# A change to a kernel

A Trainium2 kernel in raw Bass. Each change is traced through the code before it is run; then its result is given, and at the end why.

## The inputs

From the reference program:

~~~python
kernel_name = 'mk_seq_preln_d1_jaxref_r8_34f60e'
_drawn_inputs = setup_inputs
def setup_inputs(seed: int=0):
    np.random.seed(seed)
    _w = jnp.asarray
    def _L0_attn_setup():
        import jax, jax.numpy as jnp
        import numpy as np
        EPS = 1e-05
        NUM_HEADS = 16
        FEATURE_DIM = 16
        CHUNK = 64
        def _phi(x):
            f = x.shape[-1]
            return (x[..., :, None] * x[..., None, :]).reshape(*x.shape[:-1], f * f)
        key = jax.random.key(seed)
        ks = jax.random.split(key, 5)
        b, l, d = (4, 256, 128)
        h, f = (NUM_HEADS, FEATURE_DIM)
        hd = d // h
        scale = 0.02
        return {'hidden_states': jax.random.normal(ks[0], (b, l, d), jnp.float32), 'Wq': jax.random.normal(ks[1], (d, h * f), jnp.float32) * scale, 'Wk': jax.random.normal(ks[2], (d, h * f), jnp.float32) * scale, 'Wv': jax.random.normal(ks[3], (d, h * hd), jnp.float32) * scale, 'Wo': jax.random.normal(ks[4], (h * hd, d), jnp.float32) * scale}
    _L0_attn_in = _L0_attn_setup()
    def _L0_ffn_setup():
        import jax, jax.numpy as jnp
        import numpy as np
        B, S, D, E, K = (4, 256, 128, 8, 2)
        H = 4 * D
        key = jax.random.key(seed)
        ks = jax.random.split(key, 4)
        sc = lambda n: 1.0 / np.sqrt(n)
        return {'x': jax.random.normal(ks[0], (B, S, D), jnp.float32), 'gate_w': jax.random.normal(ks[1], (D, E), jnp.float32) * sc(D), 'gate_b': jnp.zeros((E,), jnp.float32), 'w1': jax.random.normal(ks[2], (E, D, H), jnp.float32) * sc(D), 'b1': jnp.zeros((E, H), jnp.float32), 'w2': jax.random.normal(ks[3], (E, H, D), jnp.float32) * sc(H), 'b2': jnp.zeros((E, D), jnp.float32)}
    _L0_ffn_in = _L0_ffn_setup()
    _d = {'L0_attn_hidden_states': _L0_attn_in['hidden_states'], 'L0_attn_Wq': _L0_attn_in['Wq'], 'L0_attn_Wk': _L0_attn_in['Wk'], 'L0_attn_Wv': _L0_attn_in['Wv'], 'L0_attn_Wo': _L0_attn_in['Wo'], 'L0_ffn_gate_w': _L0_ffn_in['gate_w'], 'L0_ffn_gate_b': _L0_ffn_in['gate_b'], 'L0_ffn_w1': _L0_ffn_in['w1'], 'L0_ffn_b1': _L0_ffn_in['b1'], 'L0_ffn_w2': _L0_ffn_in['w2'], 'L0_ffn_b2': _L0_ffn_in['b2']}
    _x0 = _d['L0_attn_hidden_states']
    _d['L0_attn_hidden_states'] = jax.random.normal(jax.random.fold_in(jax.random.key(seed), 1), (16, 256, 128), dtype=_x0.dtype)
    del _x0
    return _d
def setup_inputs(seed=0):
    import zlib
    import numpy as np
    out = dict(_drawn_inputs(seed))
    spreads = {'L0_ffn_gate_b': (0.0, 0.1), 'L0_ffn_b1': (0.0, 0.1), 'L0_ffn_b2': (0.0, 0.1)}
    factors = {}
    for name, (base, spread) in spreads.items():
        noise = np.random.default_rng([zlib.crc32(name.encode()), seed]).standard_normal(out[name].shape)
        drawn = base * np.exp(spread * noise) if base else spread * noise
        out[name] = jnp.asarray(drawn.astype(out[name].dtype))
    for name, factor in factors.items():
        out[name] = (out[name] * factor).astype(out[name].dtype)
    return out
~~~

## The kernel

This version passes the check below. Parts that the changes do not touch are left out, as marked.

~~~python
import math
import numpy as np
import concourse.bass as bass
from concourse import mybir
from contextlib import ExitStack
def after(engine, semaphore, count):
    if not (isinstance(count, int) and count <= 0):
        engine.wait_ge(semaphore, count)
def attention_moe_kernel(nc, x, Wq, Wk, Wv, Wo, gate_w, gate_b, w1, b1, w2, b2, out):
    fp32 = mybir.dt.float32
    bf16 = mybir.dt.bfloat16
    i32 = mybir.dt.int32
# ... lines 13 to 15 left out
    NB, L, D = x.shape
    P = 128
    NTK = L // P
    H, F, HD = 16, 16, 8
    E, _, FF = w1.shape
    FC = FF // P
# ... lines 22 to 26 left out
    HG = P // F
    NG = H // HG
    GROUPS = 4
    GH = H // GROUPS
    STRIP = 32
    SUB = 16
    SW = L + P
    PAIR = 2
    NP = NB // PAIR
    PT = PAIR * NTK
    DE = D + E
    ROWW = D + 3
    MEAN, FACTOR, IDCOL = D, D + 1, D + 2
# ... lines 40 to 53 left out
    with ctx:
        def sb(name, shape, dt=fp32):
            return ctx.enter_context(nc.sbuf_tensor(name, shape, dt))
        def sem(name):
            return ctx.enter_context(nc.semaphore(name))
# ... lines 59 to 61 left out
        wo_sb = sb("wo_sb", [P, DE])
        woT = sb("woT", [P, D])
# ... lines 64 to 66 left out
        w2_sb = sb("w2_sb", [P, E * FC * D])
        b1_rows = sb("b1_rows", [E * FC, P])
        b1_sb = sb("b1_sb", [P, E * FC])
        b2_sb = sb("b2_sb", [P, E * D])
        ident = sb("ident", [P, P])
        centre = sb("centre", [P, P])
        before = sb("before", [P, P], bf16)
        ones = sb("ones", [P, P], bf16)
        minus_half = sb("minus_half", [P, PAIR, NTK])
# ... lines 76 to 87 left out
        rows = sb("rows", [P, NB, NTK, ROWW])
        stats1 = sb("stats1", [P, NB, NTK, 6])
        mv1 = sb("mv1", [P, NB, NTK, 2])
        ve1 = sb("ve1", [P, NB, NTK])
        rstd1 = sb("rstd1", [P, NB, NTK])
        std1 = sb("std1", [P, NB, NTK])
        xn = [sb(f"xn{i}", [P, NTK, D]) for i in range(2)]
        xnT = [sb(f"xnT{i}", [P, L]) for i in range(2)]
        q_sb = [sb(f"q_sb{i}", [P, NG * L]) for i in range(2)]
# ... lines 97 to 106 stand in the diff
        rstd2 = sb("rstd2", [P, NB, NTK])
        raw_x = sb("raw_x", [P, NB, NTK, E])
        raw = sb("raw", [P, NB, NTK, E])
        scaled = sb("scaled", [P, PT, E])
# ... lines 111 to 127 left out
        slot_i = sb("slot_i", [P, NB, NTK], i32)
# ... lines 129 to 138 left out
        xw = [sb(f"xw{i}", [P, D]) for i in range(2)]
        xwT = [sb(f"xwT{i}", [P, P]) for i in range(XWT)]
        hT = [sb(f"hT{i}", [P, FF]) for i in range(2)]
        y_sb = [sb(f"y_sb{i}", [P, D]) for i in range(Y)]
        sc = ctx.enter_context(nc.psum_tensor("sc", [P, GH, 512], fp32))
        av, p5, p6, p7 = [ctx.enter_context(nc.psum_tensor(n, [P, 512], fp32)) for n in ("av", "p5", "p6", "p7")]
        projected = p7[:, 0:NTK * DE].rearrange("p (j d) -> p j d", j=NTK)
        counted = p7[:, NTK * DE:NTK * DE + (PT + 1) * E]
        up_bank = [[sc[:, 0, :], sc[:, 1, :]], [sc[:, 2, :], sc[:, 3, :]]]
        xw_bank = p6[:, :]
# ... lines 149 to 154 stand in the diff
        pads_in = sem("pads_in")
        pool_const = sem("pool_const")
        pool_step = sem("pool_step")
        dve_const = sem("dve_const")
        gate_step = sem("gate_step")
        gate_made = sem("gate_made")
# ... lines 161 to 171 left out
        k_ready = sem("k_ready")
        v_done = sem("v_done")
        v_ready = sem("v_ready")
        scored = sem("scored")
        squared = sem("squared")
# ... lines 177 to 186 stand in the diff
        ln2_step = sem("ln2_step")
        ln2_stats = sem("ln2_stats")
        ln2_var = sem("ln2_var")
        ln2_rstd = sem("ln2_rstd")
# ... lines 191 to 195 left out
        prefix_done = sem("prefix_done")
        counts_read = sem("counts_read")
# ... lines 198 to 210 left out
        w1_in = [sem(f"w1_in{i}") for i in range(W1)]
        b1_done = sem("b1_done")
        b1_ready = sem("b1_ready")
        down_done = sem("down_done")
# ... lines 215 to 221 stand in the diff
        PERIODS = range(-1, NB + CORE)
        def of(p, lag):
            return p - lag if 0 <= p - lag < NB else None
        def pair_of(p, lag):
            return (p - lag) // PAIR if 0 <= p - lag < NB and (p - lag) % PAIR == 0 else None
        def ln1_count(b):
            return b + 1 if b < PAIR else b // PAIR + PAIR
        def of_pair(t, k):
            return t[:, PAIR * k:PAIR * k + PAIR]
# ... lines 231 to 245 left out
        def _(sp):
            def load_x(b):
                sp.dma_start(rows[:, b, :, 0:D], x[b].rearrange("(j p) d -> p j d", p=P)).then_inc(x_in[b], 16)
            load_x(0)
            sp.dma_start(wk_sb[:, :], Wk).then_inc(wk_in, 16)
# ... lines 251 to 258 stand in the diff
            for b in range(6, NB):
                load_x(b)
            sp.dma_start(w2_sb[:, :].rearrange("p (e c n) -> p e c n", e=E, c=FC),
                         w2.rearrange("e (c f) n -> f e c n", c=FC)).then_inc(moe_w, 16)
            sp.dma_start(b1_rows[:, :], b1.rearrange("e (c f) -> (e c) f", f=P)).then_inc(moe_w, 16)
            sp.dma_start(b2_sb[:, :], b2.rearrange("e n -> (e n)").partition_broadcast(P)).then_inc(moe_w, 16)
            sp.wait_ge(pool_const, 1)
            regions = region[0:E * REGION, :].rearrange("(e r) w -> e r w", e=E)
            for lo in range(0, REGION, PADDED * P):
                sp.dma_start(regions[:, lo:lo + PADDED * P, :].rearrange("e (p k) w -> p e (k w)", p=P),
                             pad_rows[:, :, :].rearrange("p k w -> p (k w)").unsqueeze(1)
                             .broadcast_to([P, E, PADDED * ROWW])).then_inc(pads_in, 16)
            sp.dma_start(region[E * REGION:E * REGION + P, :], pad_rows[:, 0, :]).then_inc(pads_in, 16)
            def load_w1(t, e):
                after(sp, up_done, t - W1 + 1)
                sp.dma_start(w1_t[t % W1][:, :], w1[bass.ds(e, 1)].rearrange("e d n -> d (e n)")
                             ).then_inc(w1_in[t % W1], 16)
            def load_rows(t, row):
                written(sp, t - XR)
                sp.dma_start(xr[t % XR][:, :], region[bass.ds(row, P), :]).then_inc(xr_in[t % XR], 16)
            e = experts(sp, 0)
            row = loaded(sp, row_i[0][0:1, 0:WAVE], E * REGION)
            for t in range(4):
                load_w1(t, e[t])
            sp.wait_ge(rows_out[0], 16 * EARLY * PT)
# ... lines 284 to 289 left out
            e = e + experts(sp, 1)
            LEAD, SOME = 4, 4
            def places(t):
                t -= WAVE
                return loaded(sp, row_i[1][0:1, t:min(t + SOME, TILES - WAVE)], E * REGION)
            row = row + places(WAVE)
            sp.wait_ge(rows_out[1], 16 * (NP - EARLY) * PT)
# ... lines 297 to 305 left out
            for t in range(TILES - Y, TILES):
                written(sp, t)
        @block.scalar
        def _(act):
            def copy_gate():
                act.wait_ge(gate_step, 1)
                nc.scalar.copy(wv_sb[:, D:DE], av[:, 0:E]).then_inc(gate_made, 1)
                act.wait_ge(gate_step, 2)
                nc.scalar.copy(woT[:, :], p7[:, 0:D]).then_inc(gate_made, 1)
            def copy_gated_output():
                act.wait_ge(gate_step, 3)
                nc.scalar.copy(wo_sb[:, D:DE], av[:, 0:E]).then_inc(gate_made, 1)
            def square(b, g):
                act.wait_ge(scored, GROUPS * b + g + 1)
                after(act, av_done, GROUPS * (b - 1) + g + 1)
                nc.scalar.activation(scores[g][:, :, :, :].rearrange("p c a t -> p c (a t)"), sc[:, :, 0:SW],
                                     ACT.Square, scale=Q_SCALE).then_inc(squared, 1)
            def exponent(k):
                act.wait_ge(shifted_ready, k + 1)
                after(act, onehot_ready, k)
                nc.scalar.activation(expo[:, :, :], shifted[:, :, :], ACT.Exp).then_inc(expo_ready, 1)
            def copy_xnT(b):
                act.wait_ge(tn_done, b + 1)
                after(act, v_done, b - 1)
                nc.scalar.copy(xnT[b % 2][:, :], p6[:, 0:L]).then_inc(xnT_ready, 1)
            def copy_q(b):
# ... lines 332 to 350 stand in the diff
                if core is not None:
                    square(core, 0)
                if core == 0:
                    copy_gated_output()
                if new is not None and new > 0:
# ... lines 356 to 363 stand in the diff
                    copy_xnT(nxt)
                if core is not None:
# ... lines 366 to 373 stand in the diff
                nc.scalar.copy(xwT[t % XWT][:, :], xw_bank[:, 0:P]).then_inc(xwT_ready, 1)
            def normalise(t):
                act.wait_ge(xr_in[t % XR], 16 * (t // XR + 1))
                after(act, xwt_done, t - 1)
                nc.scalar.activation(xw[t % 2][:, :], xr[t % XR][:, 0:D], ACT.Identity, bias=xr[t % XR][:, MEAN:MEAN + 1],
                                     scale=xr[t % XR][:, FACTOR:FACTOR + 1]).then_inc(xw_ready, 1)
            def relu_low(t, e):
                act.wait_ge(up_done, t + 1)
                after(act, down_done, t - 1)
                for c in range(FC // 2):
                    ins = nc.scalar.activation(hT[t % 2][:, c * P:(c + 1) * P], up_bank[t % 2][0][:, c * P:(c + 1) * P],
                                               ACT.Relu, bias=b1_sb[:, bass.ds(e * FC + c, 1)])
                ins.then_inc(hT_low, 1)
            act.wait_ge(b1_done, 1)
            nc.scalar.copy(b1_sb[:, :], xw_bank[:, 0:E * FC]).then_inc(b1_ready, 1)
            e = experts(act, 0)
            normalise(0)
# ... lines 391 to 397 stand in the diff
                relu_low(t, e[t])
                if t + 2 < TILES:
# ... lines 400 to 408 stand in the diff
        @block.gpsimd
        def _(pool):
            nc.gpsimd.memset(ident[:, :], 0.0)
# ... lines 412 to 429 left out
            def mask(b, g):
                pool.wait_ge(squared, GROUPS * b + g + 1)
                nc.gpsimd.affine_select(out=scores[g][:, :, 0:2, :], in_=scores[g][:, :, 0:2, :],
                                        compare_op=ALU.is_ge, fill=0.0, base=0,
                                        pattern=[[0, GH], [0, 2], [1, P]], channel_multiplier=-1).then_inc(masked, 1)
            def norm1_root(n, at):
                pool.wait_ge(ln1_stats, n)
                nc.gpsimd.tensor_scalar_add(ve1[:, at, :], mv1[:, at, :, 1], LN_EPS).then_inc(ln1_var, 1)
                pool.wait_ge(ln1_var, n)
                nc.gpsimd.tensor_tensor(rstd1[:, at, :], ve1[:, at, :], minus_half[:, 0:at.stop - at.start, :],
                                        ALU.pow).then_inc(ln1_rstd, 1)
            def norm2_root(k):
                pool.wait_ge(ln2_stats, PAIR * k + PAIR)
                nc.gpsimd.tensor_scalar_add(of_pair(ve2, k), of_pair(rows, k)[:, :, :, FACTOR],
                                            LN_EPS).then_inc(ln2_var, 1)
                pool.wait_ge(ln2_var, k + 1)
                nc.gpsimd.tensor_tensor(of_pair(rstd2, k), of_pair(ve2, k), minus_half[:, :, :],
                                        ALU.pow).then_inc(ln2_rstd, 1)
            def scatter(b):
                pool.wait_ge(slots_ready, b // PAIR + 1)
                if b == 0:
                    pool.wait_ge(pads_in, PADS)
                for j in range(NTK):
                    nc.gpsimd.indirect_dma_start(
                        out=region, out_offset=bass.IndirectOffsetOnAxis(ap=slot_i[:, b, j:j + 1], axis=0),
                        in_=rows[:, b, j, :], in_offset=None).then_inc(rows_out[b // (PAIR * EARLY)], 16)
            nc.gpsimd.memset(pad_rows[:, :, :], 0.0)
            nc.gpsimd.iota(rows[:, :, :, IDCOL].bitcast(i32), pattern=[[L, NB], [P, NTK]], base=0,
# ... lines 458 to 460 left out
            for b in range(PAIR):
                norm1_root(b + 1, slice(b, b + 1))
# ... lines 463 to 469 left out
            for p in PERIODS:
                core, send, roots1, logits = of(p, CORE), of(p, SEND), pair_of(p, -3), pair_of(p, LOGITS)
                if p == NB:
                    scatter(send)
                    scatter(send + 1)
                    norm2_root(logits)
                if core is not None:
                    mask(core, 0)
                if roots1 is not None and roots1 > 0:
                    norm1_root(ln1_count(PAIR * roots1), slice(PAIR * roots1, PAIR * roots1 + PAIR))
                if core is not None:
                    mask(core, 1)
                if logits is not None and p < NB:
                    norm2_root(logits)
                if core is not None:
                    mask(core, 2)
                if send is not None and p < NB:
# ... lines 487 to 497 stand in the diff
        @block.vector
        def _(dve):
            def norm1_stats(batches, n):
                for b in batches:
                    dve.wait_ge(x_in[b], 16)
                    for j in range(NTK):
                        ins = nc.vector.bn_stats(stats1[:, b, j, :], rows[:, b, j, 0:D])
                ins.then_inc(ln1_step, 1)
                dve.wait_ge(ln1_step, n)
                for b in batches:
                    for j in range(NTK):
                        ins = nc.vector.bn_aggr(mv1[:, b, j, :], stats1[:, b, j, :])
                ins.then_inc(ln1_stats, 1)
            def norm1_apply(b):
                dve.wait_ge(ln1_rstd, ln1_count(b))
                after(dve, tn_done, b - 1)
                for j in range(NTK):
                    ins = nc.vector.tensor_scalar(xn[b % 2][:, j, :], rows[:, b, j, 0:D], mv1[:, b, j, 0:1],
                                                  rstd1[:, b, j:j + 1], ALU.subtract, ALU.mult)
                ins.then_inc(xn_ready, 1)
                nc.vector.tensor_tensor(std1[:, b, :], ve1[:, b, :], rstd1[:, b, :], ALU.mult)
# ... lines 519 to 527 left out
            nc.vector.tensor_scalar_add(centre[:, :], ident[:, :], -1.0 / D).then_inc(dve_const, 1)
            for b in range(PAIR):
                norm1_stats((b,), b + 1)
            norm1_apply(0)
            dve.wait_ge(pool_step, 3)
            nc.vector.tensor_scalar(upto[:, :, :], ties[0:1, :, :].rearrange("p a b -> p b a"), 0.0, None, ALU.is_gt)
            nc.vector.tensor_scalar(tile_row[:, :], tile_i[:, :], float(P), None, ALU.mult)
# ... lines 535 to 538 left out
            for i in range(2):
                for r in range(2):
                    last = nc.vector.memset(v_ext[i][:, :, r, :, SUB * r + HD:SUB * r + HD + 1], 1.0)
            last.then_inc(dve_const, 1)
            dve.wait_ge(dve_const, 5)
            def part_k(b):
                dve.wait_ge(k_done, b + 1)
                after(dve, scored, GROUPS * (b - 1))
                for r in range(2):
                    ins = nc.vector.tensor_scalar(k_sb[b % 2][r][:, :], p5[:, :], parity[:, r:r + 1], None, ALU.mult)
                ins.then_inc(k_ready, 1)
            def place_v(b):
                dve.wait_ge(v_done, b + 1)
                after(dve, av_done, GROUPS * (b - 1))
                for r in range(2):
                    nc.vector.tensor_copy(
                        v_ext[b % 2][:, :, r, :, SUB * r:SUB * r + HD],
                        projected[:, :, 0:D].rearrange("p j (x r d) -> p j x r d", r=2, d=HD)[:, :, :, r, :])
# ... lines 557 to 574 stand in the diff
                dve.wait_ge(v_ready, b + 1)
                nc.vector.tensor_tensor(raw[:, b, :, :], projected[:, :, D:DE], raw_x[:, b, :, :],
                                        ALU.add).then_inc(x2_ready, 1)
            def norm2_stats(b):
                dve.wait_ge(x2_ready, b + 1)
                for j in range(NTK):
                    ins = nc.vector.bn_stats(stats2[:, b, j, :], rows[:, b, j, 0:D])
                ins.then_inc(ln2_step, 1)
                dve.wait_ge(ln2_step, b + 1)
                for j in range(NTK):
                    ins = nc.vector.bn_aggr(rows[:, b, j, MEAN:FACTOR + 1], stats2[:, b, j, :])
                ins.then_inc(ln2_stats, 1)
            def wide(ap):
                return ap.unsqueeze(2).broadcast_to([P, PT, E])
            def shared(ap):
                return ap.unsqueeze(1).broadcast_to([P, PT, E])
            def logits_then(k, n, ins):
                ins.then_inc(logit_step, 1)
                dve.wait_ge(logit_step, 7 * k + n)
            def route_logits(k):
                def then(n, ins):
                    logits_then(k, n, ins)
                dve.wait_ge(ln2_rstd, k + 1)
                then(1, nc.vector.tensor_tensor(scaled[:, :, :], of_pair(raw, k).rearrange("p b j e -> p (b j) e"),
                                                wide(flat(of_pair(rstd2, k))), ALU.mult))
                then(2, nc.vector.tensor_tensor(logit[:, :, :], scaled[:, :, :], shared(gb_sb[:, :]), ALU.add))
                then(3, nc.vector.reduce_max(top[:, :], logit[:, :, :], AX.X))
                after(dve, expo_ready, k)
                nc.vector.tensor_tensor(shifted[:, :, :], logit[:, :, :], wide(top[:, :]),
                                        ALU.subtract).then_inc(shifted_ready, 1)
            def route_ahead(k):
                def then(n, ins):
                    logits_then(k, n, ins)
                then(4, nc.vector.tensor_tensor(gap[:, :, :, :], logit[:, :, :].unsqueeze(2).broadcast_to([P, PT, E, E]),
                                                logit[:, :, :].unsqueeze(3).broadcast_to([P, PT, E, E]), ALU.subtract))
                then(5, nc.vector.tensor_tensor(ahead[:, :, :, :], gap[:, :, :, :],
                                                ties[:, :, :].unsqueeze(1).broadcast_to([P, PT, E, E]), ALU.is_ge))
            def route_best(k):
                def then(n, ins):
                    logits_then(k, n, ins)
                then(6, nc.vector.reduce_sum(rank[:, :, :], ahead[:, :, :, :], AX.X))
                then(7, nc.vector.scalar_tensor_tensor(out=best[:, :, :], in0=rank[:, :, :], scalar=1.5,
                                                       in1=shared(number1[:, :]), op0=ALU.is_lt, op1=ALU.mult))
            def choice_then(k, n, ins):
                ins.then_inc(route_step, 1)
# ... lines 620 to 639 left out
            def route_place(k):
# ... lines 641 to 644 left out
                nc.vector.tensor_tensor(base[:, :], base[:, :], counted[:, PT * E:(PT + 1) * E],
                                        ALU.add).then_inc(counts_read, 1)
            def place_then(k, n, ins):
                ins.then_inc(place_step, 1)
# ... lines 649 to 654 left out
            def route_rows(k):
# ... lines 656 to 663 left out
                nc.vector.scalar_tensor_tensor(out=flat(of_pair(slot_i, k)), in0=chosen[:, :], scalar=float(REGION),
                                               in1=taken[:, 1, :], op0=ALU.mult, op1=ALU.add).then_inc(slots_ready, 1)
            ts = [0]
            def tabled(ins):
                ts[0] += 1
                ins.then_inc(table_step, 1)
                dve.wait_ge(table_step, ts[0])
            def table_parts(bank):
                at, parts = 0, []
# ... lines 673 to 682 left out
            def first_counts(parts):
                ntile, step = parts[0:2]
                dve.wait_ge(counts_read, EARLY)
# ... lines 686 to 690 left out
            def second_counts(parts):
                ntile, step = parts[0:2]
                dve.wait_ge(counts_read, NP)
                tabled(nc.vector.scalar_tensor_tensor(out=ntile_i[:, :], in0=base[0:1, :], scalar=1.0 / P,
                                                      in1=less[:, :], op0=ALU.mult, op1=ALU.add))
                tabled(nc.vector.tensor_copy(ntile, ntile_i[:, :]))
                nc.vector.scalar_tensor_tensor(out=step, in0=ntile, scalar=-float(P), in1=step_b[:, :],
                                               op0=ALU.mult, op1=ALU.add)
            def tiles_before(parts):
                ntile, step, cum = parts[0:3]
                tabled(nc.vector.tensor_tensor(below[:, :, :], upto[:, :, :],
                                               ntile.unsqueeze(1).broadcast_to([1, E, E]), ALU.mult))
                tabled(nc.vector.reduce_sum(cum, below[:, :, :], AX.X))
            def tiles_passed(parts):
                step, cum, tile_e, skipped = parts[1], parts[2], parts[4], parts[5]
                tabled(nc.vector.tensor_tensor(passed[:, :, :], tile_no[:, :].unsqueeze(2).broadcast_to([1, WIDE, E]),
                                               over_tiles(cum), ALU.is_ge))
                nc.vector.reduce_sum(tile_e, passed[:, :, :], AX.X)
                tabled(nc.vector.tensor_tensor(skipped, passed[:, :, :], over_tiles(step), ALU.mult))
            def tiles_packed(parts):
                tile_e, skipped, skip, weighted = parts[4:8]
                nc.vector.reduce_sum(skip, skipped, AX.X)
                tabled(nc.vector.scalar_tensor_tensor(
                    out=weighted, in0=tile_e.rearrange("p (n k) -> p n k", n=WORDS), scalar=float(E - 1),
                    in1=powers[:, :].unsqueeze(1).broadcast_to([1, WORDS, PACK]), op0=ALU.min, op1=ALU.mult))
            def table_done(parts, w, at):
                skip, weighted, packed, t_row = parts[6:10]
                nc.vector.reduce_sum(packed, weighted, AX.X)
                tabled(nc.vector.tensor_tensor(t_row, skip, at[:, :], ALU.add))
                nc.vector.tensor_scalar(row_i[w][:, :], t_row, float(E * REGION), None, ALU.min)
                nc.vector.tensor_copy(expert_i[w][:, :], packed).then_inc(table_ready[w], 1)
            def first_left(parts):
                cum, had, first_b, more = parts[2], parts[3], parts[4][:, 0:1], parts[6][:, 0:E]
                rest = REGION / P + whole(True)
                tabled(nc.vector.tensor_scalar(upto_w[:, 1:E + 1], cum, float(WAVE), None, ALU.min))
                tabled(nc.vector.scalar_tensor_tensor(out=had[:, 0:E], in0=cum, scalar=float(WAVE), in1=upto_w[:, 0:E],
                                                      op0=ALU.min, op1=ALU.subtract))
                nc.vector.memset(had[:, E:E + 1], 0.0)
                nc.vector.tensor_scalar(first_b, had[:, 0:1], float(P), None, ALU.mult)
                tabled(nc.vector.tensor_scalar(less[:, :], had[:, 0:E], -1.0, rest, ALU.mult, ALU.add))
                tabled(nc.vector.tensor_tensor(more, had[:, 1:E + 1], less[:, :], ALU.add))
                nc.vector.tensor_scalar(step_b[:, :], more, float(P), REGION - P * rest, ALU.mult, ALU.add)
                nc.vector.tensor_tensor(tile_row_b[:, :], tile_row[:, :], first_b.broadcast_to([1, WIDE]),
                                        ALU.add).then_inc(left_ready, 1)
            first, second = table_parts(p6), table_parts(p7)
            for p in PERIODS:
                if p == NB:
                    first_counts(first)
                    tiles_before(first)
                    tiles_passed(first)
                    tiles_packed(first)
# ... lines 742 to 769 stand in the diff
                    norm1_stats((PAIR * stats, PAIR * stats + 1), ln1_count(PAIR * stats))
                if logits is not None:
                    if logits == 0:
                        dve.wait_ge(bias_in, 16)
                    route_logits(logits)
                    route_ahead(logits)
                    route_best(logits)
            def relu_high(t, e):
                dve.wait_ge(up_done, t + 1)
                after(dve, down_done, t - 1)
                for c in range(FC // 2, FC):
                    at = (c - FC // 2) * P
                    ins = nc.vector.tensor_scalar(hT[t % 2][:, c * P:(c + 1) * P], up_bank[t % 2][1][:, at:at + P],
                                                  b1_sb[:, bass.ds(e * FC + c, 1)], 0.0, ALU.add, ALU.max)
                ins.then_inc(hT_high, 1)
            def begin_y(t, e):
                written(dve, t - Y)
                nc.vector.tensor_tensor(y_sb[t % Y][:, :], xr[t % XR][:, 0:D], b2_sb[:, bass.ds(e * D, D)],
                                        ALU.add).then_inc(y_begun, 1)
            def end_y(t):
                dve.wait_ge(down_done, t + 1)
                dve.wait_ge(y_begun, t + 1)
                nc.vector.tensor_tensor(y_sb[t % Y][:, :], down_bank[t % 2][:, 0:D], y_sb[t % Y][:, :],
                                        ALU.add).then_inc(y_ready, 1)
# ... lines 794 to 832 stand in the diff
            e = experts(dve, 0)
            dve.wait_ge(b1_ready, 1)
            for t in range(TILES):
# ... lines 836 to 844 left out
        def _(pe):
            def mm(o, l, r, start=True, stop=True):
                return nc.tensor.matmul(o, lhsT=l, rhs=r, start=start, stop=stop)
            def transpose(o, i):
                return nc.tensor.transpose(o, i, ident[:, :])
            def score_group(b, g):
                if g == 0:
                    pe.wait_ge(q_ready, b + 1)
                    pe.wait_ge(k_ready, b + 1)
                after(pe, squared, GROUPS * b + g)
                q, k, at = q_sb[b % 2], k_sb[b % 2][g % 2], (g // 2) * L
                for c in range(GH):
                    strip = slice(STRIP * c, STRIP * (c + 1))
                    mm(sc[:, c, P:SW], k[strip, at:at + P], q[strip, at:at + L])
                for c in range(GH):
                    strip = slice(STRIP * c, STRIP * (c + 1))
                    last = mm(sc[:, c, 0:P], k[strip, at + P:at + L], q[strip, at + P:at + L])
                last.then_inc(scored, 1)
            def weigh(b, g):
                gg, r = g // 2, g % 2
                pe.wait_ge(masked, GROUPS * b + g + 1)
                if g == 0:
                    pe.wait_ge(v_ready, b + 1)
                    after(pe, u_ready, b)
                    if b == 0:
                        pe.wait_ge(gate_made, 3)
                v, half = v_ext[b % 2], gg * L
                for c in range(GH):
                    mm(av[STRIP * c:STRIP * (c + 1), half:half + L], v[:, 0, r, GH * gg + c, :],
                       scores[g][:, c, 1:3, :], start=r == 0, stop=False)
                for c in range(GH):
# ... lines 876 to 889 stand in the diff
                for j in range(NTK):
                    last = transpose(p6[:, j * P:(j + 1) * P], xn[b % 2][:, j, :])
                last.then_inc(tn_done, 1)
            def project_q(b):
                pe.wait_ge(xnT_ready, b + 1)
                for g in range(NG):
# ... lines 896 to 902 stand in the diff
            def project_v(b):
                after(pe, x2_ready, b - 2)
                after(pe, v_ready, b)
# ... lines 906 to 927 stand in the diff
                last.then_inc(prefix_done, 1)
# ... lines 929 to 934 stand in the diff
                mm(av[:, 0:E], woT[:, :], wv_sb[:, D:DE]).then_inc(gate_step, 1)
            pe.wait_ge(dve_const, 2)
            transpose_xn(0)
            pe.wait_ge(wk_in, 16)
            pe.wait_ge(xnT_ready, 1)
            project_k(0)
            pe.wait_ge(attn_w, ATTN_WEIGHTS)
            project_q(0)
            centre_gate()
            for p in PERIODS:
                new, core, late, tail = of(p, 0), of(p, CORE), of(p, LATE), of(p, TAIL)
                nxt, choice = of(p, -1), pair_of(p, CHOICE)
                if core is not None:
                    score_group(core, 0)
# ... lines 949 to 982 stand in the diff
                transpose(xw_bank[:, 0:P], xw[t % 2][:, :]).then_inc(xwt_done, 1)
            def go_up(t):
                pe.wait_ge(w1_in[t % W1], 16 * (t // W1 + 1))
                pe.wait_ge(xwT_ready, t + 1)
                if t == 0:
                    pe.wait_ge(squared, GROUPS * NB)
                after(pe, hT_low, t - 1)
                after(pe, hT_high, t - 1)
                for c in range(FC):
                    at = (c % (FC // 2)) * P
                    last = mm(up_bank[t % 2][c // (FC // 2)][:, at:at + P], w1_t[t % W1][:, c * P:(c + 1) * P],
                              xwT[t % XWT][:, :])
                last.then_inc(up_done, 1)
            def go_down(t, e):
                pe.wait_ge(hT_low, t + 1)
                pe.wait_ge(hT_high, t + 1)
                after(pe, y_ready, t - 1)
# ... lines 1000 to 1006 stand in the diff
                last.then_inc(down_done, 1)
            pe.wait_ge(moe_w, MOE_WEIGHTS)
            pe.wait_ge(left_ready, 1)
            nc.tensor.transpose(xw_bank[:, 0:E * FC], b1_rows[:, :], ident[0:E * FC, 0:E * FC]).then_inc(b1_done, 1)
            project_o(NB - 2)
# ... lines 1012 to 1016 left out
            transpose_xw(1)
            for t in range(TILES):
                go_up(t)
# ... lines 1020 to 1037 stand in the diff
def kernel(**inputs):
    import numpy as _np
    import concourse.bacc as _bacc
    from concourse import mybir as _mybir
# ... lines 1042 to 1053 left out
~~~

## The check

Each version is built for the chip and then run in the instruction-level simulator with its race detector on. The run must end, and the outputs must be finite and agree with the reference within bounds. A version can fail by a data race, a semaphore race, a deadlock, NaN or inf, wrong values, a read of memory that it has not written, or a refusal by the build. The simulator fills memory that was never written with NaN and refuses most reads of bytes that still belong to an earlier tile.

## Change 1, to the kernel above

~~~diff
--- before.py
+++ after.py
@@ -97,10 +97,10 @@
         k_sb = [[sb(f"k_sb{i}{r}", [P, NG * L]) for r in range(2)] for i in range(2)]
         v_ext = [sb(f"v_ext{i}", [P, NTK, 2, H // 2, STRIP]) for i in range(2)]
         scores = [sb(f"scores{g}", [P, GH, 3, P]) for g in range(GROUPS)]
-        u_sb = sb("u_sb", [P, NG * L])
-        den = sb("den", [P, NG * NTK, HG])
-        rden = sb("rden", [P, NG * NTK, HG])
-        o_sb = sb("o_sb", [P, NTK, NG, HG * HD])
+        u_sb = sb("u_sb", [P, NG, L // STRIP, 2, SUB])
+        den = sb("den", [P, NG * L // STRIP, 2])
+        rden = sb("rden", [P, NG * L // STRIP, 2])
+        o_sb = sb("o_sb", [P, L // STRIP, NG, 2, HD])
         oT = sb("oT", [P, L])
         stats2 = sb("stats2", [P, NB, NTK, 6])
         ve2 = sb("ve2", [P, NB, NTK])
@@ -149,6 +149,7 @@
         down_bank = [av[:, :], p5[:, :]]
         wk_in = sem("wk_in")
         attn_w = sem("attn_w")
+        wo_in = sem("wo_in")
         gate_in = sem("gate_in")
         bias_in = sem("bias_in")
         moe_w = sem("moe_w")
@@ -177,10 +178,7 @@
         masked = sem("masked")
         av_done = sem("av_done")
         u_ready = sem("u_ready")
-        tu_done = sem("tu_done")
         den_step = sem("den_step")
-        o_ready = sem("o_ready")
-        to_done = sem("to_done")
         oT_ready = sem("oT_ready")
         wo_done = sem("wo_done")
         x2_ready = sem("x2_ready")
@@ -215,7 +213,7 @@
         y_begun = sem("y_begun")
         y_ready = sem("y_ready")
         y_out = [sem(f"y_out{i}") for i in range(Y)]
-        ATTN_WEIGHTS = 3 * 16
+        ATTN_WEIGHTS = 2 * 16
         MOE_WEIGHTS = 3 * 16
         PADS = (REGION // (PADDED * P) + 1) * 16
         CORE, LATE, TAIL, LOGITS, CHOICE, SEND = 1, 2, 3, 4, 5, 6
@@ -251,8 +249,12 @@
             load_x(1)
             sp.dma_start(wq_sb[:, :], Wq).then_inc(attn_w, 16)
             sp.dma_start(gw_sb[:, :], gate_w).then_inc(gate_in, 16)
-            sp.dma_start(wo_sb[:, 0:D], Wo).then_inc(attn_w, 16)
             sp.dma_start(wv_sb[:, 0:D], Wv).then_inc(attn_w, 16)
+            by_half = Wo.rearrange("(g c x) n -> g c x n", g=NG, x=2 * HD)
+            for c in range(GH):
+                for g in range(NG):
+                    at = STRIP * c + 2 * HD * g
+                    sp.dma_start(wo_sb[at:at + 2 * HD, 0:D], by_half[g, c]).then_inc(wo_in, 16)
             for b in range(2, 6):
                 load_x(b)
             sp.dma_start(gb_sb[:, :], gate_b.partition_broadcast(P)).then_inc(bias_in, 16)
@@ -332,19 +334,11 @@
                 act.wait_ge(q_done, b + 1)
                 after(act, scored, GROUPS * (b - 1))
                 nc.scalar.copy(q_sb[b % 2][:, :], p6[:, :]).then_inc(q_ready, 1)
-            def copy_u(b):
-                act.wait_ge(av_done, GROUPS * (b + 1))
-                after(act, tu_done, b)
-                nc.scalar.copy(u_sb[:, :], av[:, :]).then_inc(u_ready, 1)
-            def copy_oT(b):
-                act.wait_ge(to_done, b + 1)
-                after(act, wo_done, b)
-                nc.scalar.copy(oT[:, :], p7[:, 0:L]).then_inc(oT_ready, 1)
             copy_xnT(0)
             copy_q(0)
             copy_gate()
             for p in PERIODS:
-                new, core, late, nxt = of(p, 0), of(p, CORE), of(p, LATE), of(p, -1)
+                new, core, nxt = of(p, 0), of(p, CORE), of(p, -1)
                 choice = pair_of(p, CHOICE)
                 if choice is not None:
                     exponent(choice)
@@ -356,8 +350,6 @@
                     copy_q(new)
                 if core is not None:
                     square(core, 1)
-                if late is not None:
-                    copy_u(late)
                 if core is not None:
                     square(core, 2)
                 if nxt is not None and nxt > 0:
@@ -366,8 +358,6 @@
                     square(core, 3)
                 if p == NB:
                     exponent(NP - 2)
-                if late is not None:
-                    copy_oT(late)
             def copy_xwT(t):
                 act.wait_ge(xwt_done, t + 1)
                 after(act, up_done, t - XWT + 1)
@@ -391,7 +381,6 @@
             normalise(1)
             copy_xwT(0)
             copy_xwT(1)
-            copy_u(NB - 1)
             normalise(2)
             act.wait_ge(b1_ready, 1)
             for t in range(TILES):
@@ -400,9 +389,7 @@
                     copy_xwT(t + 2)
                 if t + 3 < TILES:
                     normalise(t + 3)
-                if t == 1:
-                    copy_oT(NB - 1)
-                if t == 5:
+                if t == 3:
                     exponent(NP - 1)
                 if t == WAVE - 3:
                     e = e + experts(act, 1)
@@ -487,11 +474,11 @@
                     scatter(send)
                 if core is not None:
                     mask(core, 3)
+            norm2_root(NP - 1)
             scatter(NB - 4)
-            norm2_root(NP - 1)
             scatter(NB - 3)
             for t in range(TILES):
-                if t == 8:
+                if t == 6:
                     scatter(NB - 2)
                     scatter(NB - 1)
                 send_result(t)
@@ -557,18 +544,25 @@
                 nc.vector.tensor_tensor(raw_x[:, b, :, :], projected[:, :, D:DE],
                                         std1[:, b, :].unsqueeze(2).broadcast_to([P, NTK, E]),
                                         ALU.mult).then_inc(v_ready, 1)
+            def spread(b):
+                dve.wait_ge(av_done, GROUPS * (b + 1))
+                nc.vector.transpose(u_sb[:, :, :, :, :].rearrange("p g n r w -> p (g n r w)"), av[:, :]).then_inc(u_ready, 1)
             def divide(b):
-                dve.wait_ge(tu_done, b + 1)
-                heads = p5[:, :].rearrange("p (j h w) -> p j h w", h=HG, w=SUB)
+                dve.wait_ge(u_ready, b + 1)
+                heads = u_sb[:, :, :, :, :].rearrange("p g n r w -> p (g n) r w")
                 nc.vector.tensor_scalar_add(den[:, :, :], heads[:, :, :, HD], ATT_EPS).then_inc(den_step, 1)
-                dve.wait_ge(den_step, 2 * b + 1)
+                dve.wait_ge(den_step, 3 * b + 1)
                 nc.vector.reciprocal(rden[:, :, :], den[:, :, :]).then_inc(den_step, 1)
-                dve.wait_ge(den_step, 2 * b + 2)
-                after(dve, to_done, b)
-                nc.vector.tensor_tensor(o_sb[:, :, :, :].rearrange("p j g (h d) -> p (j g) h d", d=HD),
-                                        heads[:, :, :, 0:HD],
-                                        rden[:, :, :].unsqueeze(3).broadcast_to([P, NG * NTK, HG, HD]),
-                                        ALU.mult).then_inc(o_ready, 1)
+                dve.wait_ge(den_step, 3 * b + 2)
+                for g in range(NG):
+                    half = slice(g * (L // STRIP), (g + 1) * (L // STRIP))
+                    ins = nc.vector.tensor_tensor(o_sb[:, :, g, :, :], heads[:, half, :, 0:HD],
+                                                  rden[:, half, :].unsqueeze(3).broadcast_to([P, L // STRIP, 2, HD]),
+                                                  ALU.mult)
+                ins.then_inc(den_step, 1)
+                dve.wait_ge(den_step, 3 * b + 3)
+                after(dve, wo_done, b)
+                nc.vector.transpose(oT[:, :], o_sb[:, :, :, :, :].rearrange("p n g r d -> p (n g r d)")).then_inc(oT_ready, 1)
             def residual(b):
                 dve.wait_ge(wo_done, b + 1)
                 nc.vector.tensor_tensor(rows[:, b, :, 0:D], projected[:, :, 0:D], rows[:, b, :, 0:D], ALU.add)
@@ -742,28 +736,27 @@
                     table_done(first, 0, tile_row)
                 new, late, tail, nxt = of(p, 0), of(p, LATE), of(p, TAIL), of(p, -1)
                 stats, logits, choice = pair_of(p, -4), pair_of(p, LOGITS), pair_of(p, CHOICE)
+                if tail is not None:
+                    residual(tail)
+                    norm2_stats(tail)
                 if choice is not None:
                     route_sum(choice)
                     route_score(choice)
                     route_onehot(choice)
+                if nxt is not None and nxt > 0:
+                    norm1_apply(nxt)
+                if late is not None:
+                    spread(late)
+                    divide(late)
+                if p == NB:
+                    first_left(first)
                 if new is not None:
                     part_k(new)
-                if tail is not None:
-                    residual(tail)
-                    norm2_stats(tail)
-                if p == NB:
-                    first_left(first)
-                if nxt is not None and nxt > 0:
-                    norm1_apply(nxt)
-                if new is not None:
                     place_v(new)
                 if p == 0:
                     norm1_stats((2, 3), ln1_count(2))
                 if choice is not None:
                     route_place(choice)
-                if late is not None:
-                    divide(late)
-                if choice is not None:
                     route_taken(choice)
                     route_rows(choice)
                 if stats is not None:
@@ -794,39 +787,39 @@
             def late_piece(t):
                 k = NP - 1
                 if t == 0:
-                    divide(NB - 1)
+                    residual(NB - 1)
+                    norm2_stats(NB - 1)
+                if t == 1:
                     route_place(k - 1)
                     route_taken(k - 1)
-                if t == 1:
+                if t == 2:
                     route_rows(k - 1)
-                if t == 2:
-                    residual(NB - 1)
-                    norm2_stats(NB - 1)
+                    route_logits(k)
+                if t == 3:
+                    route_ahead(k)
                 if t == 4:
-                    route_logits(k)
-                if t == 5:
-                    route_ahead(k)
-                if t == 6:
                     route_best(k)
                     route_sum(k)
-                if t == 7:
+                if t == 5:
                     route_score(k)
                     route_onehot(k)
-                if t == 8:
+                if t == 6:
                     route_place(k)
                     route_taken(k)
-                if t == 9:
+                if t == 7:
                     route_rows(k)
                     second_counts(second)
-                if t == 10:
+                if t == 8:
                     dve.wait_ge(left_ready, 1)
                     tiles_before(second)
                     tiles_passed(second)
-                if t == 11:
+                if t == 9:
                     tiles_packed(second)
                     table_done(second, 1, tile_row_b)
+            residual(NB - 2)
             route_sum(NP - 2)
-            residual(NB - 2)
+            spread(NB - 1)
+            divide(NB - 1)
             route_score(NP - 2)
             route_onehot(NP - 2)
             norm2_stats(NB - 2)
@@ -876,14 +869,6 @@
                     last = mm(av[STRIP * c:STRIP * (c + 1), half + P:half + L], v[:, 1, r, GH * gg + c, :],
                               scores[g][:, c, 0, :], start=False, stop=r == 1)
                 last.then_inc(av_done, 1)
-            def transpose_u(b):
-                pe.wait_ge(u_ready, b + 1)
-                after(pe, k_ready, min(b + 3, NB))
-                for g in range(NG):
-                    for j in range(NTK):
-                        c = j * NG + g
-                        last = transpose(p5[:, c * P:(c + 1) * P], u_sb[:, g * L + j * P:g * L + (j + 1) * P])
-                last.then_inc(tu_done, 1)
             def transpose_xn(b):
                 pe.wait_ge(xn_ready, b + 1)
                 after(pe, q_ready, b)
@@ -896,7 +881,7 @@
                     last = mm(p6[:, g * L:(g + 1) * L], wq_sb[:, g * P:(g + 1) * P], xnT[b % 2][:, :])
                 last.then_inc(q_done, 1)
             def project_k(b):
-                after(pe, o_ready, b - 2)
+                after(pe, k_ready, b)
                 for g in range(NG):
                     last = mm(p5[:, g * L:(g + 1) * L], wk_sb[:, g * P:(g + 1) * P], xnT[b % 2][:, :])
                 last.then_inc(k_done, 1)
@@ -906,22 +891,19 @@
                 for j in range(NTK):
                     last = mm(projected[:, j, :], xnT[b % 2][:, j * P:(j + 1) * P], wv_sb[:, :])
                 last.then_inc(v_done, 1)
-            def transpose_o(b):
-                pe.wait_ge(o_ready, b + 1)
+            def project_o(b):
+                pe.wait_ge(oT_ready, b + 1)
                 after(pe, x2_ready, b)
                 after(pe, v_ready, min(b + 3, NB))
-                after(pe, counts_read, (b + LATE - CHOICE) // PAIR + 1)
-                for j in range(NTK):
-                    last = transpose(p7[:, j * P:(j + 1) * P], o_sb[:, j, :, :].rearrange("p g n -> p (g n)"))
-                last.then_inc(to_done, 1)
-            def project_o(b):
-                pe.wait_ge(oT_ready, b + 1)
+                after(pe, counts_read, min((b + LATE - CHOICE) // PAIR, NP - 3) + 1)
+                if b == 0:
+                    pe.wait_ge(gate_made, 3)
                 for j in range(NTK):
                     last = mm(projected[:, j, :], oT[:, j * P:(j + 1) * P], wo_sb[:, :])
                 last.then_inc(wo_done, 1)
             def prefix(k):
                 pe.wait_ge(onehot_ready, k + 1)
-                pe.wait_ge(x2_ready, min(PAIR * k + CHOICE - TAIL + 1, NB))
+                pe.wait_ge(x2_ready, min(PAIR * k + CHOICE - TAIL + 1, NB) if k < NP - 2 else NB)
                 mm(counted, before[:, :], onehot[:, PT:2 * PT + 1, :], stop=False)
                 for n in range(1, PT + 1):
                     last = mm(counted, ones[:, :], onehot[:, PT - n:2 * PT + 1 - n, :], start=False, stop=n == PT)
@@ -929,6 +911,7 @@
             def centre_gate():
                 pe.wait_ge(gate_in, 16)
                 mm(av[:, 0:E], centre[:, :], gw_sb[:, :]).then_inc(gate_step, 1)
+                pe.wait_ge(wo_in, GH * NG * 16)
                 transpose(p7[:, 0:D], wo_sb[:, 0:D]).then_inc(gate_step, 1)
             def gate_output():
                 pe.wait_ge(gate_made, 2)
@@ -949,34 +932,28 @@
                 if core == 0:
                     gate_output()
                     project_v(0)
+                if tail is not None:
+                    project_o(tail)
                 if new is not None and new > 0:
                     project_q(new)
-                    project_k(new)
                 if core is not None:
                     score_group(core, 1)
                 if late is not None:
                     weigh(late, 2)
                     weigh(late, 3)
-                if tail is not None:
-                    project_o(tail)
                 if core is not None:
                     score_group(core, 2)
+                if new is not None and new > 0:
+                    project_k(new)
+                    project_v(new)
                 if choice is not None:
                     prefix(choice)
-                if new is not None and new > 0:
-                    project_v(new)
-                if late is not None:
-                    transpose_u(late)
                 if nxt is not None and nxt > 0:
                     transpose_xn(nxt)
                 if core is not None:
                     score_group(core, 3)
-                    if p == NB:
-                        transpose_o(late)
                     weigh(core, 0)
                     weigh(core, 1)
-                if late is not None and p < NB:
-                    transpose_o(late)
             def transpose_xw(t):
                 pe.wait_ge(xw_ready, t + 1)
                 after(pe, xwT_ready, t)
@@ -1000,7 +977,7 @@
                 if t == 0:
                     pe.wait_ge(u_ready, NB)
                 if t == 1:
-                    pe.wait_ge(o_ready, NB)
+                    pe.wait_ge(k_ready, NB)
                 for c in range(FC):
                     last = mm(down_bank[t % 2][:, 0:D], hT[t % 2][:, c * P:(c + 1) * P],
                               w2_sb[:, bass.ds(e * (FC * D) + c * D, D)], start=c == 0, stop=c == FC - 1)
@@ -1020,18 +997,15 @@
                 if t == WAVE:
                     e = e + experts(pe, 1)
                 if t == 0:
-                    transpose_u(NB - 1)
-                    prefix(NP - 2)
+                    project_o(NB - 1)
                 if t + 2 < TILES:
                     transpose_xw(t + 2)
                 if t:
                     go_down(t - 1, e[t - 1])
-                if t == 8:
+                if t == 1:
+                    prefix(NP - 2)
+                if t == 6:
                     prefix(NP - 1)
-                if t == 1:
-                    transpose_o(NB - 1)
-                if t == 2:
-                    project_o(NB - 1)
             go_down(TILES - 1, e[TILES - 1])
 _INS = ['L0_attn_hidden_states', 'L0_attn_Wq', 'L0_attn_Wk', 'L0_attn_Wv', 'L0_attn_Wo', 'L0_ffn_gate_w',
         'L0_ffn_gate_b', 'L0_ffn_w1', 'L0_ffn_b1', 'L0_ffn_w2', 'L0_ffn_b2']
~~~

### Trace

1. Hunks in order.
- `u_sb`, `den`, `rden`, `o_sb` reshaped; element counts stay 512, 32, 32, 256.
- `wo_in` added; `tu_done`, `o_ready`, `to_done` removed; `ATTN_WEIGHTS` becomes 32.
- SP: `Wo` loaded in 8 pieces of 16 rows on `wo_in`.
- ACT: `copy_u`, `copy_oT` removed; `exponent(NP - 1)` moves to t = 3.
- Pool: `norm2_root(NP - 1)` first; last scatters at t = 6.
- DVE: new `spread`, new `divide` (three `den_step` increments, writes `oT`); period and `late_piece` reordered.
- PE: `transpose_u`, `transpose_o` removed; new waits in `project_k`, `project_o`, `prefix`, `centre_gate`, `go_down`; calls reordered.
Constants: NB 16, NP 8, NG 2, GH 4, PT 4; periods run -1..16.

2. Legality. `nc.vector.transpose` reads `av` (PSUM, fp32, 128×512) and `o_sb` (SBUF, 128×256), and writes SBUF. The Trainium skill ("VectorE: DVE Perf Modes") states that this transpose turns independent 32×32 blocks; both shapes divide by 32, and VectorE may read PSUM. The multiply has two SBUF inputs, both from partition 0, each with three free dims.

3. Layout. `av` holds partition 32c+16r+d, column g·256+32n+i. The block transpose gives partition 32c+i, column (g, n, r, w): the new `u_sb` shape. `heads[:, :, :, HD]` is the ones column `SUB * r + HD`. `o_sb` columns are (n, g, r, d), 32 per n, so `oT` has partition 32c+16g+8r+d, column token 32n+i. Before, `oT` row was g·64 + (2c+r)·8 + d. `by_half[g, c]` is `Wo` row g·64+16c+x with x = 8r+d, landing at `STRIP * c + 2 * HD * g` + x. The rows match, and the 8 pieces cover all 128 partitions. `woT` and `gate_output` produce the gate columns in the same permuted row order.

4. DMA counts. `attn_w` keeps Wq and Wv: 32. `wo_in` gets 8×16 = 128 = `GH * NG * 16`, waited in full by PE before any read of `wo_sb`.

5. `av`, `u_sb`, `den`, `o_sb`. `spread(b)` waits `av_done` ≥ 4(b+1); `weigh(b+1, 0)` waits `u_ready` ≥ b+1; `go_down(0)` waits 16. The dropped `tu_done` wait: `spread(b)` overwrites `u_sb` after `divide(b-1)` waited `den_step` ≥ 3b, the multiplies' increment. `den_step` reads 1,2,3 at b = 0 and 46,47,48 at b = 15. `o_sb` is rewritten after `u_ready` ≥ b+1, from a DVE instruction later than the previous `oT` transpose.

6. `oT`. The write waits `wo_done` ≥ b, `project_o(b)` waits `oT_ready` ≥ b+1. Both directions are covered.

7. `p5`. Its only DVE reader is now `part_k`; `after(pe, k_ready, b)` and `k_ready` ≥ 16 in `go_down(1)` close it.

8. `projected` in `p7`. PE order: `project_o(p-3)`, then `project_v(p)`. `project_o(b)` waits `v_ready` ≥ b+3, the count after `place_v(b+2)`. `project_v(p)` waits `x2_ready` ≥ p-2, `residual(p-3)`. The `woT` copy is covered by `gate_made` ≥ 2 before `project_v(0)`.

9. `counted` shares the bank (columns 272..311). Does `prefix(k)` collide with DVE reads of `projected`? The Trainium skill ("PSUM — Partial Sum Buffer") states that two engines on one bank and quadrant collide even at disjoint columns. `prefix(k)` runs at p = 2k+5: p = 5 (k 0), 9 (k 2), 15 (k 5). PE now issues `project_v(p)` and then `prefix(k)`. DVE issues `part_k(p)`, `place_v(p)`, `route_place(k)`. `place_v(p)` waits `v_done` ≥ p+1 and an old `av_done`, then reads `p7` columns 0..271 three times on all quadrants. `prefix(0)` waits `onehot_ready` ≥ 1 and `x2_ready` ≥ 3; both increments come before `place_v(5)` in the DVE stream, so they say nothing about it. No `v_ready` wait stands in `prefix`, and nothing makes `place_v(5)` wait `prefix_done`. Before the change `prefix` preceded `project_v`, and matmuls complete in program order, so `v_done` placed the read after the prefix writes. That ordering is gone: five matmuls write `p7` right after `v_done` fires while `place_v` is released to read it. Same at p = 7, 9, 11, 13 and 15. This is an unordered PE write against a DVE read in one bank.

10. The `route_place` read of `counted`. Its leading lines are left out. `project_o(b)` waits `counts_read` ≥ min((b-3)//2, 5)+1: b = 3 gives 1 (period 6, `route_place(0)` ran at 5); b = 13 gives 6; b = 14, 15 give 6, which is `route_place(5)`. `route_place(6)` follows `prefix(6)`, which waits `x2_ready` ≥ 16, after `project_o(15)` and its residual. `project_v(p+1)` follows `project_o(p-2)` on PE. Closed by those waits.

11. Deadlock in a steady period p. DVE `residual(p-3)` needs `project_o(p-3)`, which needs `oT_ready` and `v_ready` from period p-1. `norm1_apply(p+1)` needs `tn_done` ≥ p, from p-1. `spread(p-2)` needs `weigh(p-2, 3)`, which PE reaches through `project_q`, `score_group(core, 1)` and masks. Pool's `norm2_root(logits)` precedes `mask(core, 2)` and needs `ln2_stats` ≥ 2k+2 at p = 2k+4, from `norm2_stats(p-3)`, first on DVE. ACT's `exponent(choice)` needs `route_logits` of p-1. `part_k(p)` needs `project_k(p)`, behind `score_group(core, 2)` only. `route_place` needs `prefix`, whose inputs are earlier. No cycle at p = 3, 8, 15.

12. Tail. At p = 16 pool runs `scatter(10)`, `scatter(11)` (needs `route_rows(5)`, p = 15), then `norm2_root(6)`, needing `residual(13)` ← `project_o(13)` ← `score_group(15, 0)`; none needs a mask of core 15. `spread(14)` follows the masks of core 14. `weigh(15, 2..3)` lie in lines left out. `project_o(15)` at t = 0 needs `divide(15)`, before the DVE tile loop. `norm2_root(7)` needs `late_piece(0)`. `route_place(6)` at DVE t = 1 needs PE's `prefix(6)` at t = 1, behind `go_down(0)`; the place of `late_piece` against `relu_high`, and `send_result`, are left out. The printed lines show no cycle.

13. Table scratch. `first = table_parts(p6)` is used at the start of p = 16 as before; `first_left` still precedes `left_ready`. `second` in `p7` starts at `second_counts`, which waits `counts_read` ≥ 8, after the last PE write to `p7`.

14. Weighing. Layout, counts and waits on `u_sb`, `oT`, `p5` hold. The one fault shown by printed lines is step 9: `prefix(k)` writing bank `p7` with nothing ordering it against `place_v(p)` reading `projected`, first at p = 5. The missing edge is absent on every schedule. The bytes are disjoint, so the finding rests on the bank rule. A tail deadlock would come later and is not shown. The forecast is a PSUM bank race.

Verdict before the run: it fails with a data race (chance of passing: 22 in 100).

### Result

The version failed with a data race.

~~~text
PsumBankConflict: PSUM bank conflict (core 0): DVE READ(p7) and the earlier PE WRITE(p7) both use PSUM bank 7, partitions 0-31, and nothing orders them: the earlier instruction is PE instruction #342 and engine DVE is only synchronized with PE instructions through #337.
Prior Instruction I-5433 :  PE Matmult out=[dt.float32@p7_set+272:[[512, 128], [1, 40]]] in=[dt.bfloat16@onehot_set:[[72, 128], [1, 40]], dt.bfloat16@ones_set:[[128, 128], [1, 128]]] start_tensor_calc=False stop_tensor_calc=True tile_size=(128, 128) tile_position=(0, 0)  update:S[prefix_done]++1
Current Instruction I-2885 : DVE TensorCopy wait:S[av_done]>=16 out=[dt.float32@v_ext1_set:[[1024, 128], [512, 2], [32, 8], [1, 8]]] in=[dt.float32@p7_set:[[512, 128], [136, 2], [16, 8], [1, 8]]] 
~~~

## Trying a fix

Step 9 found it: PE #342, the last matmul of `prefix(0)` at column 272, against the `place_v(5)` copy waiting `av_done` ≥ 16, with DVE synchronized only through #337. Issuing `prefix` before `project_v` again lets `v_done` cover it in every choice period, without another count.

~~~diff
--- before.py
+++ after.py
@@ -946,7 +946,8 @@
                 if new is not None and new > 0:
                     project_k(new)
-                    project_v(new)
                 if choice is not None:
                     prefix(choice)
+                if new is not None and new > 0:
+                    project_v(new)
                 if nxt is not None and nxt > 0:
                     transpose_xn(nxt)
~~~

`v_done` now follows the five prefix matmuls, and the `x2_ready` wait in `prefix` puts them after `place_v(p-1)` and `residual(p-3)`. PE stalls on `onehot_ready` before `project_v(p)`, but DVE makes the onehot before `place_v(p)` from inputs already issued, so no cycle appears. The `counts_read` wait still guards `counted` from the next `project_o`. The remaining risk is a second fault in the reordered tail, partly in left-out lines. Chance of passing: 83 in 100.

The patched version passed the check.

The pass confirms that `prefix` ahead of `project_v` closes the bank conflict; this is in the simulator, as the patched version was not run on a chip. The patch cures the fault and keeps the rest of the change. It gives up `project_v(new)` running while PE would wait for `onehot_ready`. Another place is `prefix`, with a `v_ready` wait of `min(PAIR * k + CHOICE + 1, NB)`; that was not run.

## Why change 1 failed

The deciding rule is in the Trainium skill ("PSUM — Partial Sum Buffer"): two engines on one bank and quadrant collide even at disjoint columns, and matmuls complete in program order. In the original kernel `prefix` stood before `project_v`, so `v_done` also covered the prefix writes.

A chip would be harmed when the two overlap: that page reports status 1004 and mostly wrong data for the colliding read.

The trace in hindsight. Step 9 decided it, and the message reports the pair and the period that it named. Three details of steps 7 and 11 are false, and none changes the verdict. Step 7 calls `part_k` the only DVE reader of `p5`, but `end_y` also reads it through `down_bank[1]` for odd tiles, guarded by the unchanged `y_ready` wait in `go_down`. Step 11 dates `tn_done` ≥ p to period p-1, but `transpose_xn(p-1)` is issued in period p-2, which only loosens the wait. Step 11 also puts `project_k(p)` behind `score_group(core, 2)` only. On PE it also follows `project_o(tail)`, `project_q(new)`, `score_group(core, 1)` and the two `weigh(late, ...)` calls, whose waits are met by work of earlier periods or by work that does not need `part_k(p)`.

Steps 10 and 12 rested partly on left-out lines (the head of `route_place`, `send_result`, the place of `late_piece`, the last `weigh` calls). The patched version differs from the failing one only in the order of `prefix` and `project_v`, so in the simulator its pass settles the tail deadlock doubt of step 12, the legality of step 2 and the layout of step 3. Step 14's doubt over disjoint bytes is settled by the message: the check goes by bank.

To carry over. When matmul calls are reordered on PE and two results share a PSUM bank, check each VectorE or ScalarE access to that bank against every PE write to the same bank and quadrant, not only against the write of its own columns. The access can wait on a semaphore that is incremented by that write or by a later matmul, or PE can wait, before that write, on a semaphore that is incremented once the access is done.
